# A change to a kernel

A Trainium2 kernel in Tile for eight cores. Each change is traced through the code before it is run; then its result is given, and at the end why.

## The inputs

From the reference program:

~~~python
kernel_name = 'mk_prb_d1_jaxref_r8_47fc06'
~~~

The reference program's inputs, by name, type and shape, before any split over the cores:

~~~text
L0_attn_hidden_states: bfloat16 [1, 1024, 256]
L0_attn_Wq_down: bfloat16 [64, 256]
L0_attn_bq_down: bfloat16 [64]
L0_attn_Wkv_down: bfloat16 [64, 256]
L0_attn_bkv_down: bfloat16 [64]
L0_attn_Wq_up: bfloat16 [128, 64]
L0_attn_bq_up: bfloat16 [128]
L0_attn_Wk_up: bfloat16 [128, 64]
L0_attn_bk_up: bfloat16 [128]
L0_attn_Wv_up: bfloat16 [256, 64]
L0_attn_bv_up: bfloat16 [256]
L0_attn_Wo: bfloat16 [256, 256]
L0_attn_bo: bfloat16 [256]
L0_ffn_router_w: bfloat16 [8, 256]
L0_ffn_gate_up_proj: bfloat16 [8, 256, 1024]
L0_ffn_down_proj: bfloat16 [8, 512, 256]
L0_ffn_shared_gate_w: bfloat16 [256, 512]
L0_ffn_shared_up_w: bfloat16 [256, 512]
L0_ffn_shared_down_w: bfloat16 [512, 256]
~~~

## The kernel

This version passes the check below.

~~~python
import numpy as np
import ml_dtypes
from contextlib import ExitStack
import concourse.bass as bass
import concourse.tile as tile
from concourse import mybir
BF = mybir.dt.bfloat16
F32 = mybir.dt.float32
ALU = mybir.AluOpType
ACT = mybir.ActivationFunctionType
AX = mybir.AxisListType
ENG = mybir.EngineType
bf16 = ml_dtypes.bfloat16
P = 128
NT = 8
H = 256
CAP = 64
SHIFT = 50.0
def input_shard_spec():
    return {}
def _consts():
    ident = np.eye(P, dtype=np.float32)
    tri = np.triu(np.ones((P, P), np.float32), 1)
    iota = np.broadcast_to(np.arange(256, dtype=np.float32), (P, 256))
    cpc = np.concatenate([tri, iota], 1).astype(bf16)
    inv = 1.0 / 10000.0 ** (np.arange(0, 64, 2, dtype=np.float64) / 64)
    inv = np.concatenate([inv, inv])
    tok = (np.arange(P)[None, :] * NT + np.arange(NT)[:, None]).astype(np.float64)
    ang = tok[None] * inv[:, None, None]
    c, s = np.cos(ang), np.sin(ang)
    rk = np.zeros((P, 2, NT, P), np.float32)
    for h in range(4):
        r = slice(32 * h, 32 * h + 16)
        r2 = slice(32 * h + 16, 32 * h + 32)
        d = slice(16 * h, 16 * h + 16)
        rk[r, 0], rk[r2, 0] = c[d], s[d]
        rk[r, 1], rk[r2, 1] = s[d], c[d]
    ct, sn = c.transpose(2, 1, 0), s.transpose(2, 1, 0)
    rq = np.stack([ct, sn, sn, ct], 2)
    return ident.astype(bf16), cpc, rk.astype(bf16), np.ascontiguousarray(rq).astype(bf16)
def kernel(tc, ins, outs):
    nc = tc.nc
    x_d = ins["L0_attn_hidden_states"]
    out = outs[0]
    id_np, cpc_np, rk_np, rq_np = _consts()
    id_d = nc.inline_tensor(id_np, name="identc")
    cpc_d = nc.inline_tensor(cpc_np, name="cpc")
    rk_d = nc.inline_tensor(rk_np, name="ropek")
    rq_d = nc.inline_tensor(rq_np, name="ropeq")
    eio_d = nc.inline_tensor(np.tile(np.arange(8, dtype=np.float32), (P, 2)), name="eiota")
    hof_d = nc.inline_tensor(np.array([[0.0], [256.0]], np.float32), name="halfoff")
    with ExitStack() as st:
        sb = st.enter_context(tc.sbuf_pool(name="sb", bufs=1))
        wk = st.enter_context(tc.sbuf_pool(name="wk", bufs=2))
        th_pool = st.enter_context(tc.sbuf_pool(name="thp", bufs=4))
        pt_pool = st.enter_context(tc.sbuf_pool(name="ptp", bufs=16))
        sc_ps = st.enter_context(tc.psum_pool(name="scps", bufs=2))
        ms_ps = st.enter_context(tc.psum_pool(name="msps", bufs=3))
        av_ps = st.enter_context(tc.psum_pool(name="avps", bufs=1))
        def T(shape, dt, name):
            return sb.tile(shape, dt, name=name)
        def ms(shape, dt, name):
            return ms_ps.tile(shape, dt, tag="ms", name=name)
        def flat(t):
            return t[:].rearrange("p a b -> p (a b)")
        V, A, G, PE = nc.vector, nc.scalar, nc.gpsimd, nc.tensor
        xap = x_d[0].rearrange("(p t) h -> p t h", t=NT)
        main = tc.block(schedule_with_timeline_sim=True)
        main.__enter__()
        x_sb = T([P, NT, H], BF, "x_sb")
        identt = T([P, P], BF, "ident_sb")
        ident = identt[:]
        cpc = T([P, 384], BF, "cpc_sb")
        tri, iota = cpc[:, 0:128], cpc[:, 128:384]
        ones = T([P, P], BF, "ones")
        warm = T([P, 512], BF, "warm")
        nhalf = T([P, 6], F32, "nhalf")
        dum = T([P, 2], F32, "dum")
        floor = T([1, 512], BF, "floor")
        V.memset(warm[:], 0.0)
        V.memset(dum[:], 0.0)
        V.memset(floor[:], 0.0)
        V.memset(floor[:, 0:272].rearrange("o (h d) -> o h d", d=17)[:, :, 16:17], 1e-36)
        V.memset(nhalf[:], -0.5)
        V.memset(ones[:], 1.0)
        qz = T([P, 2, 4, 2, 16], BF, "qz")
        V.memset(qz[:], 0.0)
        wu = T([P, 4, 64], BF, "wu")
        wdn = T([64, 2, H], BF, "wdn")
        bur = T([1, 2, P], BF, "bur")
        bdn = T([64, 2], BF, "bdn")
        bup = T([P, 2], BF, "bup")
        A.dma_start(out=identt[:], in_=id_d[:, :])
        A.dma_start(out=x_sb[:, 0:2, :], in_=xap[:, 0:2, :])
        A.dma_start(out=wdn[:, 0, :], in_=ins["L0_attn_Wkv_down"][:, :])
        G.dma_start(out=wu[:, 0, :], in_=ins["L0_attn_Wk_up"][:, :])
        G.dma_start(out=wu[:, 3, :], in_=ins["L0_attn_Wq_up"][:, :])
        G.dma_start(out=bdn[:, 1:2], in_=ins["L0_attn_bq_down"][:].unsqueeze(1))
        G.dma_start(out=bur[:, 1, :], in_=ins["L0_attn_bq_up"].rearrange("(o d) -> o d", o=1))
        G.dma_start(out=wu[:, 1:3, :], in_=ins["L0_attn_Wv_up"].rearrange("(c p) l -> p c l", p=P))
        pid = nc.sync.partition_id()
        half = pid % 2
        par = (pid + 9 - half * 2) % 8
        xm = T([P, 2, H], BF, "xm")
        x_own = xm[:, 0, :]
        nc.sync.dma_start(out=xm[:, 0:1, :], in_=xap[:, bass.ds(pid, 1), :])
        nc.sync.dma_start(out=wdn[:, 1, :], in_=ins["L0_attn_Wq_down"][:, :])
        A.activation(dum[:, 1:2], dum[:, 0:1], ACT.Exp)
        vaug = T([P, NT, 16, 17], BF, "vaug")
        V.memset(vaug[:, :, :, 16:17], 1.0)
        nc.sync.dma_start(out=bdn[:, 0:1], in_=ins["L0_attn_bkv_down"][:].unsqueeze(1))
        nc.sync.dma_start(out=bur[:, 0, :], in_=ins["L0_attn_bk_up"].rearrange("(o d) -> o d", o=1))
        nc.sync.dma_start(out=x_sb[:, 2:4, :], in_=xap[:, 2:4, :])
        nc.sync.dma_start(out=x_sb[:, 4:8, :], in_=xap[:, 4:8, :])
        ropeq = T([P, 4, 64], BF, "ropeq")
        rope = T([P, 2, NT * P], BF, "rope")
        nc.sync.dma_start(out=xm[:, 1:2, :], in_=xap[:, bass.ds(par, 1), :])
        wr = T([8, H], BF, "wr")
        nc.sync.dma_start(out=wr[:], in_=ins["L0_ffn_router_w"][:, :])
        nc.sync.dma_start(out=cpc[:], in_=cpc_d[:, :])
        eiota = T([P, 2, 8], F32, "eiota_sb")
        nc.sync.dma_start(out=flat(eiota), in_=eio_d[:, :])
        hof = T([P, 1], F32, "hof")
        nc.sync.dma_start(out=hof[:], in_=hof_d[bass.ds(half, 1), :].partition_broadcast(P))
        nc.sync.dma_start(out=ropeq[:].unsqueeze(1), in_=rq_d[:, bass.ds(pid, 1), :, :])
        nc.sync.dma_start(out=rope[:], in_=rk_d.rearrange("p a t q -> p a (t q)"))
        wg = [T([P, 2, 1024], BF, f"wg{e}") for e in range(4)]
        wd = [T([P, 4, H], BF, f"wd{e}") for e in range(4)]
        wsd = T([P, 4, H], BF, "wsd")
        wo = T([P, 2, H], BF, "wo")
        bo = T([1, H], BF, "bo")
        wsg = T([P, 2, 2, 512], BF, "wsg")
        nc.sync.dma_start(out=bup[:], in_=ins["L0_attn_bv_up"].rearrange("(c p) -> p c", p=P))
        nc.sync.dma_start(out=bo[:], in_=ins["L0_attn_bo"].rearrange("(o d) -> o d", o=1))
        for e in range(4):
            nc.sync.dma_start(
                out=wg[e][:],
                in_=ins["L0_ffn_gate_up_proj"].rearrange("e (c p) f -> p (e c) f", p=P)[
                    :, bass.ds(half * 8 + e * 2, 2), :
                ],
            )
        for e in range(4):
            nc.sync.dma_start(
                out=wd[e][:],
                in_=ins["L0_ffn_down_proj"].rearrange("e (c p) h -> p (e c) h", p=P)[
                    :, bass.ds(half * 16 + e * 4, 4), :
                ],
            )
        nc.sync.dma_start(out=wo[:], in_=ins["L0_attn_Wo"].rearrange("(c p) i -> p c i", p=P))
        nc.sync.dma_start(
            out=wsg[:, :, 0, :], in_=ins["L0_ffn_shared_gate_w"].rearrange("(c p) f -> p c f", p=P)
        )
        nc.sync.dma_start(
            out=wsg[:, :, 1, :], in_=ins["L0_ffn_shared_up_w"].rearrange("(c p) f -> p c f", p=P)
        )
        nc.sync.dma_start(
            out=wsd[:], in_=ins["L0_ffn_shared_down_w"].rearrange("(c p) h -> p c h", p=P)
        )
        vpid = nc.vector.partition_id()
        vpar = (vpid + 9 - (vpid % 2) * 2) % 8
        order = ExitStack()
        acc = av_ps.tile([P, 512], F32, tag="av", name="acc")
        av1 = acc[:, 0:136].rearrange("p (h d) -> p h d", d=17)
        av2 = acc[:, 136:272].rearrange("p (h d) -> p h d", d=17)
        lgp = acc[:, 272:296].rearrange("p (a b) -> p a b", a=3)
        cum = acc[:, 296:320].rearrange("p (a b) -> p a b", a=3)
        okp = acc[0:1, 320:336]
        bvp = acc[:, 336:338]
        kc = acc[:, 338:339]
        def dummy(n, cols=512):
            for _ in range(n):
                PE.matmul(acc[:, 0:cols], lhsT=warm[:, 0:128], rhs=warm[:, 0:cols], start=True, stop=True)
        def filler(n, cols=128, gate=None):
            for _ in range(n):
                PE.matmul(
                    acc[:, 384 : 384 + cols], lhsT=warm[:, 0:128],
                    rhs=(warm if gate is None else gate)[:, 0:cols],
                    start=False, stop=False, skip_group_check=True,
                )
        def accum(dst, lhsT, rhs):
            PE.matmul(dst, lhsT=lhsT, rhs=rhs, start=False, stop=False, skip_group_check=True)
        stats = T([P, 10, 6], F32, "stats")
        mv = T([P, 10, 2], F32, "mv")
        rstd = T([P, 10], F32, "rstd")
        xn = T([P, 10, H], BF, "xn")
        def src(t):
            return x_sb[:, t, :] if t < 8 else xm[:, t - 8, :]
        def stat(t):
            V.bn_stats(stats[:, t, :], src(t))
        def rs(t0, n):
            for t in range(t0, t0 + n):
                V.bn_aggr(mv[:, t, :], stats[:, t, :])
            V.tensor_scalar(rstd[:, t0 : t0 + n], mv[:, t0 : t0 + n, 1], 1e-5, None, ALU.add)
            G.tensor_tensor(rstd[:, t0 : t0 + n], rstd[:, t0 : t0 + n], nhalf[:, 0:n], ALU.pow)
        def norm(t):
            V.tensor_scalar(
                xn[:, t, :], src(t), mv[:, t, 0:1], rstd[:, t : t + 1], ALU.subtract, ALU.mult
            )
        wT = T([64, 512], BF, "wT")
        wc = T([64, H], BF, "wc")
        wst = T([64, 2, 8], F32, "wst")
        kvE = T([P, 2, 384], BF, "kvE")
        qE = T([P, 2, P], BF, "qE")
        q1 = T([P, 2, P], BF, "q1")
        q2 = T([P, 2, P], BF, "q2")
        xT = T([P, NT, 2, P], BF, "xT")
        ktok = T([P, NT, P], BF, "ktok")
        kT = T([P, 3, NT * P], BF, "kT")
        wjunk = T([64, H], BF, "wjunk")
        def transp(p):
            xp = ms([P, 2, 2, P], BF, "xp")
            for k in range(2):
                for c in range(2):
                    PE.transpose(xp[:, k, c, :], x_sb[:, 2 * p + k, c * 128 : (c + 1) * 128], ident)
            return xp
        def rawT(b, tile_):
            for c in range(2):
                PE.transpose(tile_[:, c, :], xm[:, b, c * 128 : (c + 1) * 128], ident)
        kcol = T([P, 1], F32, "kcol")
        bkp = T([1, P], BF, "bkp")
        def kmm(t, dst, lo, hi):
            for c in range(2):
                PE.matmul(dst, lhsT=xT[:, t, c, :], rhs=kvE[:, c, lo:hi], start=c == 0, stop=c == 1)
        def kfin(p, src_ps):
            V.tensor_tensor(
                ktok[:, 2 * p : 2 * p + 2, :], src_ps,
                rstd[:, 2 * p : 2 * p + 2].unsqueeze(2).broadcast_to([P, 2, P]), ALU.mult,
            )
        def kqmm(p):
            kq = ms([P, 2, P], F32, "kq")
            for k in range(2):
                kmm(2 * p + k, kq[:, k, :], 0, 128)
            return kq[:]
        def kbackT(p):
            kp = ms([P, 256], BF, "kp")
            for k in range(2):
                PE.transpose(kp[:, k * 128 : (k + 1) * 128], ktok[:, 2 * p + k, :], ident)
            return kp
        def kTe(p, kp):
            V.tensor_scalar(kT[:, 0, p * 256 : (p + 1) * 256], kp[:], kcol[:], None, ALU.add)
        def vmm(p):
            vp = ms([P, 2, H], F32, "vp")
            for k in range(2):
                kmm(2 * p + k, vp[:, k, :], 128, 384)
            return vp
        def vev(p, vp, ks=(0, 1)):
            for k in ks:
                t = 2 * p + k
                src_ps = vp[:, k, :].rearrange("p (h d) -> p h d", d=16)
                V.tensor_scalar(vaug[:, t, :, 0:16], src_ps, rstd[:, t : t + 1], None, ALU.mult)
        order.enter_context(tc.manual_schedule(engines={ENG.PE, ENG.Activation, ENG.DVE}))
        dummy(6)
        stat(0)
        stat(1)
        stat(8)
        rs(8, 1)
        rs(0, 2)
        xp0 = transp(0)
        V.tensor_copy(xT[:, 0:2], xp0[:])
        A.activation(wjunk[:], wdn[:, 0, :], ACT.Copy, scale=-1.0 / H, accum_out=wst[:, 0, 0:1])
        A.activation(wc[:], wdn[:, 0, :], ACT.Identity, bias=wst[:, 0, 0:1])
        dummy(2, 128)
        wtp = ms([64, 256], BF, "wtp")
        PE.transpose(wtp[:, 0:128], wu[:, 0, :], ident)
        A.copy(
            wT[:, 0:128].rearrange("p (h a i) -> p a h i", h=4, a=2),
            wtp[:, 0:128].rearrange("p (a h i) -> p a h i", a=2, h=4),
        )
        dummy(4, 128)
        G.tensor_copy(
            bkp[:].rearrange("o (h a i) -> o a h i", h=4, a=2),
            bur[:, 0, :].rearrange("o (a h i) -> o a h i", a=2, h=4),
        )
        cb = sc_ps.tile([P, 2, 512], F32, tag="sc", name="cb")
        cb2 = sc_ps.tile([P, 2, 512], F32, tag="sc", name="cb2")
        for c in range(2):
            PE.matmul(
                cb[:, 0, c * 128 : (c + 1) * 128], lhsT=wc[:, c * 128 : (c + 1) * 128],
                rhs=wT[:, 0:128], start=True, stop=True,
            )
        V.tensor_copy(kvE[:, :, 0:128], cb[:, 0, 0:256].rearrange("p (c k) -> p c k", c=2))
        PE.transpose(wtp[:, 128:256], wu[:, 3, :], ident)
        A.copy(wT[:, 384:512], wtp[:, 128:256])
        PE.matmul(acc[:], lhsT=ones[0:1, :], rhs=floor[:], start=True, stop=False, skip_group_check=True)
        for c in range(2):
            PE.matmul(
                cb[:, 1, c * 128 : (c + 1) * 128], lhsT=wdn[:, 1, c * 128 : (c + 1) * 128],
                rhs=wT[:, 384:512], start=True, stop=True,
            )
        A.copy(qE[:], cb[:, 1, 0:256].rearrange("p (c k) -> p c k", c=2))
        norm(8)
        stat(2)
        stat(3)
        kfin(0, kqmm(0))
        rs(2, 2)
        stat(4)
        xop = ms([P, 2, P], BF, "xop")
        for c in range(2):
            PE.transpose(xop[:, c, :], xn[:, 8, c * 128 : (c + 1) * 128], ident)
        xoT = T([P, 2, P], BF, "xoT")
        A.copy(xoT[:], xop[:])
        accum(kc, wT[:, 0:128], bdn[:, 0:1])
        accum(kc, bkp[:], ones[0:1, 0:1])
        A.copy(kcol[:], kc)
        qp = cb2[:, 0, 0:128]
        PE.matmul(
            qp, lhsT=bdn[:, 1:2].broadcast_to([64, P]), rhs=wT[:, 384:512], start=True, stop=False
        )
        PE.matmul(qp, lhsT=ones[0:1, :], rhs=bur[:, 1, :], start=False, stop=False)
        xp1 = transp(1)
        for c in range(2):
            PE.matmul(qp, lhsT=xoT[:, c, :], rhs=qE[:, c, :], start=False, stop=c == 1)
        kp = kbackT(0)
        V.tensor_copy(
            qz[:, 0, :, 0, :], qp[:, 0:64].rearrange("p (h i) -> p h i", h=4)
        )
        A.copy(qz[:, 1, :, 1, :], qp[:, 64:128].rearrange("p (h i) -> p h i", h=4))
        V.tensor_scalar(kT[:, 0, 0:256], kp[:], kcol[:], None, ALU.add)
        V.tensor_copy(xT[:, 2:4], xp1[:])
        xp2 = transp(2)
        qzp = ms([P, 2, P], BF, "qzp")
        for v in range(2):
            PE.transpose(qzp[:, v, :], qz[:, v].rearrange("p h a i -> p (h a i)"), ident)
        A.copy(q1[:], qzp[:])
        A.copy(xT[:, 4:6], xp2[:])
        sps = {}
        def smm(i):
            ph, p, hp = i // 8, (i % 8) // 2, i % 2
            sp = sc_ps.tile([P, 2, 512], F32, tag="sc", name="sp")
            n = 512 if i < 6 else 256
            PE.matmul(sp[:, 0, 0:n], lhsT=warm[:, 0:128], rhs=warm[:, 0:n], start=True, stop=True)
            for k in range(2):
                ck = 2 * p + k
                cs = slice(ck * 128, (ck + 1) * 128)
                for g in range(1 if ph == 0 else 2):
                    for j in range(2):
                        r = slice(32 * (hp * 2 + j), 32 * (hp * 2 + j) + 32)
                        if ph == 0:
                            PE.matmul(
                                sp[:, j, k * 256 : (k + 1) * 256], lhsT=kT[r, 0, cs],
                                rhs=q1[r].rearrange("p g q -> p (g q)"), start=True, stop=True,
                            )
                        else:
                            PE.matmul(
                                sp[:, j, k * 256 + g * 128 : k * 256 + (g + 1) * 128],
                                lhsT=kT[r, 1 + g, cs], rhs=q2[r, g, :], start=True, stop=True,
                            )
            sps[i] = sp
        def scores(i):
            sp = sps.pop(i)
            pt = pt_pool.tile([P, 2, 2, 2, P], BF, name="pt")
            A.activation(
                pt[:].rearrange("p a b c d -> p (a b c d)"), sp[:].rearrange("p a b -> p (a b)"),
                ACT.Exp, scale=0.25, bias=-SHIFT,
            )
            return pt
        def avmm(i, pt, av):
            ph, p, hp = i // 8, (i % 8) // 2, i % 2
            for k in range(2):
                ck = 2 * p + k
                for j in range(2):
                    for g in range(2):
                        hh = g * 4 + hp * 2 + j
                        PE.matmul(
                            av[:, hh, :], lhsT=pt[:, j, k, g, :], rhs=vaug[:, ck, ph * 8 + hh, :],
                            start=False, stop=ck == 7, skip_group_check=True,
                        )
        an = T([P, 2, P], BF, "an")
        anT = T([P, 2, P], BF, "anT")
        ok = T([P, 16], BF, "ok")
        okc = T([P, 1], F32, "okc")
        flag = T([1, 1], mybir.dt.int32, "flag")
        def check(ph, av):
            u = wk.tile([P, 8], F32, name="u")
            V.tensor_scalar(u[:], av[:, :, 16], 1e36, okc[:], ALU.is_lt, ALU.mult)
            V.scalar_tensor_tensor(
                ok[:, ph * 8 : ph * 8 + 8], av[:, :, 16], 1e-30, u[:], ALU.is_gt, ALU.mult
            )
        def avnorm(ph, av):
            rc = wk.tile([P, 8], F32, name="rc")
            V.reciprocal(rc[:], av[:, :, 16])
            V.tensor_tensor(
                an[:, ph, :].rearrange("p (h d) -> p h d", d=16), av[:, :, 0:16],
                rc[:].unsqueeze(2).broadcast_to([P, 8, 16]), ALU.mult,
            )
        def glu(h_out, g_ps, u_ps, n, shp, part=2, th=None):
            if part != 1:
                th = th_pool.tile([P, 512], BF, name="th")
            a = wk.tile([P, 512], BF, name="ga")
            def v(t):
                return t[:, 0:n].rearrange("p (a b) -> p a b", b=shp)
            if part != 1:
                A.activation(v(th), g_ps, ACT.Tanh, scale=0.5)
            if part == 0:
                return th
            V.scalar_tensor_tensor(v(a), v(th), 1.0, g_ps, ALU.add, ALU.mult)
            V.scalar_tensor_tensor(h_out, v(a), 0.5, u_ps, ALU.mult, ALU.mult)
        def krope(g, lo, hi):
            G.tensor_tensor(kT[:, 1 + g, lo:hi], kT[:, 0, lo:hi], rope[:, g, lo:hi], ALU.mult)
        rt = T([P, 2, 4, 2, 16], BF, "rt")
        ta = T([P, 2, 64], BF, "ta")
        tb = T([P, 2, 64], BF, "tb")
        def qrope():
            for d, ab in ((ta, 0), (tb, 1)):
                G.tensor_tensor(
                    d[:].rearrange("p a (h i) -> p a h i", h=4),
                    qz[:, ab, :, ab, :].unsqueeze(1).broadcast_to([P, 2, 4, 16]),
                    ropeq[:, 2 * ab : 2 * ab + 2, :].rearrange("p a (h i) -> p a h i", h=4), ALU.mult,
                )
            def hv(t, k):
                return t[:, k, :].rearrange("p (h i) -> p h i", h=4)
            G.tensor_tensor(rt[:, 0, :, 0, :], hv(ta, 0), hv(tb, 0), ALU.subtract)
            G.tensor_tensor(rt[:, 0, :, 1, :], hv(tb, 0), hv(ta, 0), ALU.subtract)
            G.tensor_tensor(
                rt[:, 1], hv(ta, 1).unsqueeze(2).broadcast_to([P, 4, 2, 16]),
                hv(tb, 1).unsqueeze(2).broadcast_to([P, 4, 2, 16]), ALU.add,
            )
        def qback():
            qrp = ms([P, 2, P], BF, "qrp")
            for g in range(2):
                PE.transpose(qrp[:, g, :], rt[:, g].rearrange("p h a i -> p (h a i)"), ident)
            return qrp
        pts = {}
        kq1 = kqmm(1)
        smm(0)
        smm(1)
        pts[0] = scores(0)
        pts[1] = scores(1)
        stat(5)
        rs(4, 2)
        stat(6)
        kfin(1, kq1)
        kp1 = kbackT(1)
        xp = transp(3)
        stat(7)
        kTe(1, kp1)
        kq2 = kqmm(2)
        rs(6, 2)
        V.tensor_copy(xT[:, 6:8], xp[:])
        kfin(2, kq2)
        smm(2)
        pts[2] = scores(2)
        rtx = ms([P, 2, 264], BF, "rtx")
        for c in range(2):
            PE.transpose(rtx[:, c, 256:264], wr[:, c * 128 : (c + 1) * 128], ident[0:8, 0:8])
        for b in range(2):
            rawT(b, rtx[:, :, b * 128 : (b + 1) * 128])
        stat(9)
        xrT = T([P, 2, 264], BF, "xrT")
        V.tensor_copy(xrT[:], rtx[:])
        kp2 = kbackT(2)
        smm(3)
        kTe(2, kp2)
        kq3 = kqmm(3)
        rs(9, 1)
        kfin(3, kq3)
        for b in range(2):
            for c in range(2):
                accum(lgp[:, b, :], xrT[:, c, b * 128 : (b + 1) * 128], xrT[:, c, 256:264])
        for c in range(2):
            accum(lgp[:, 2, :], ones[:], xrT[:, c, 256:264])
        qrope()
        kp3 = kbackT(3)
        lg = T([P, 3, 8], F32, "lg")
        V.tensor_copy(lg[:], lgp)
        nl = T([P, 2, 8], F32, "nl")
        for b in range(2):
            V.scalar_tensor_tensor(
                nl[:, b, :], lg[:, 2, :], mv[:, 8 + b, 0:1], lg[:, b, :], ALU.mult, ALU.subtract
            )
        kTe(3, kp3)
        krope(0, 0, 512)
        krope(1, 0, 512)
        smm(4)
        wtv = ms([64, 256], BF, "wtv")
        PE.transpose(wtv[:, 0:128], wu[:, 1, :], ident)
        PE.transpose(wtv[:, 128:256], wu[:, 2, :], ident)
        A.copy(wT[:, 128:384], wtv[:])
        pts[3] = scores(3)
        mn = T([P, 2], F32, "mn")
        V.tensor_reduce(mn[:], nl[:], AX.X, ALU.min)
        rk = T([P, 2, 8], F32, "rk")
        V.tensor_tensor(rk[:], nl[:], mn[:].unsqueeze(2).broadcast_to([P, 2, 8]), ALU.is_gt)
        sco = T([P, 2], F32, "sco")
        V.tensor_tensor(sco[:], mn[:], rstd[:, 8:10], ALU.mult)
        V.scalar_tensor_tensor(rk[:], rk[:], 100.0, eiota[:], ALU.mult, ALU.add)
        idx = T([P, 2], F32, "idx")
        V.tensor_reduce(idx[:], rk[:], AX.X, ALU.min)
        sel = T([P, 2, 8], BF, "sel")
        V.tensor_tensor(sel[:], eiota[:], idx[:].unsqueeze(2).broadcast_to([P, 2, 8]), ALU.is_equal)
        vb = ms([P, 512], F32, "vb")
        for c in range(2):
            PE.matmul(
                vb[:, c * 256 : (c + 1) * 256], lhsT=wc[:, c * 128 : (c + 1) * 128],
                rhs=wT[:, 128:384], start=True, stop=True,
            )
        smm(5)
        A.copy(kvE[:, :, 128:384], vb[:].rearrange("p (c k) -> p c k", c=2))
        pts[4] = scores(4)
        A.activation(sco[:], sco[:], ACT.Tanh, scale=-0.5)
        pts[5] = scores(5)
        norm(9)
        for c in range(2):
            accum(bvp[:, c : c + 1], ident, bup[:, c : c + 1])
            accum(bvp[:, c : c + 1], wT[:, 128 + c * 128 : 256 + c * 128], bdn[:, 0:1])
        accum(cum[:, 0, :], tri, sel[:, 0, :])
        accum(cum[:, 1, :], tri, sel[:, 1, :])
        accum(cum[:, 1, :], ones[:], sel[:, 0, :])
        for b in range(2):
            accum(cum[:, 2, :], ones[:], sel[:, b, :])
        vp = vmm(0)
        smm(6)
        pts[6] = scores(6)
        cmx = T([P, 1], F32, "cmx")
        V.tensor_reduce(cmx[:], cum[:, 2, :], AX.X, ALU.max)
        V.tensor_scalar(okc[:], cmx[:], CAP + 0.5, None, ALU.is_lt)
        rnk = T([P, 2, 8], F32, "rnk")
        V.tensor_tensor(rnk[:], cum[:, 0:2, :], sel[:], ALU.mult)
        slot = T([P, 2], F32, "slot")
        V.tensor_reduce(slot[:], rnk[:], AX.X, ALU.add)
        V.scalar_tensor_tensor(slot[:], idx[:], float(CAP), slot[:], ALU.mult, ALU.add)
        V.tensor_scalar(slot[:], slot[:], hof[:], None, ALU.subtract)
        p0 = T([P, 2, 256], BF, "p0")
        for b in range(2):
            V.tensor_scalar(p0[:, b, :], iota, slot[:, b : b + 1], None, ALU.is_equal)
        bv = T([P, 2], BF, "bv")
        V.tensor_copy(bv[:], bvp)
        V.tensor_scalar(sco[:], sco[:], 0.5, 0.5, ALU.mult, ALU.add)
        xs = T([P, 2, H], BF, "xs")
        for b in range(2):
            V.tensor_scalar(xs[:, b, :], xn[:, 8 + b, :], sco[:, b : b + 1], None, ALU.mult)
        qrp = qback()
        krope(0, 512, 1024)
        krope(1, 512, 1024)
        xep = ms([P, 2, 256], F32, "xep")
        for c in range(2):
            for b in range(2):
                PE.matmul(
                    xep[:, c, :], lhsT=xs[:, b, c * 128 : (c + 1) * 128], rhs=p0[:, b, :],
                    start=b == 0, stop=b == 1,
                )
        V.tensor_copy(q2[:], qrp[:])
        vev(0, vp, (0,))
        smm(7)
        pts[7] = scores(7)
        xe = T([P, 2, 256], BF, "xe")
        V.tensor_copy(xe[:], xep[:])
        smm(8)
        vev(0, vp, (1,))
        hr = T([P, 4, 256], BF, "hr")
        def gmm(e):
            gu = ms([P, 2, 4, CAP], F32, "gu")
            for k in range(2):
                for f in range(4):
                    for c in range(2):
                        f0 = k * 512 + f * 128
                        PE.matmul(
                            gu[:, k, f, :], lhsT=wg[e][:, c, f0 : f0 + 128],
                            rhs=xe[:, c, e * CAP : (e + 1) * CAP], start=c == 0, stop=c == 1,
                            skip_group_check=True,
                        )
            return gu
        def gt(gu):
            return glu(None, gu[:, 0], gu[:, 1], 4 * CAP, CAP, 0)
        def gv(e, gu, th):
            glu(hr[:, :, e * CAP : (e + 1) * CAP], gu[:, 0], gu[:, 1], 4 * CAP, CAP, 1, th)
        gu0 = gmm(0)
        t0 = gt(gu0)
        smm(9)
        pts[8] = scores(8)
        gu1 = gmm(1)
        gv(0, gu0, t0)
        t1 = gt(gu1)
        avmm(0, pts[0], av1)
        smm(10)
        pts[9] = scores(9)
        gu2 = gmm(2)
        gv(1, gu1, t1)
        t2 = gt(gu2)
        smm(11)
        pts[10] = scores(10)
        gu3 = gmm(3)
        gv(2, gu2, t2)
        t3 = gt(gu3)
        avmm(1, pts[1], av1)
        vp = vmm(1)
        gv(3, gu3, t3)
        smm(12)
        pts[11] = scores(11)
        p0p = ms([P, 2, 2, P], BF, "p0p")
        for sl in range(2):
            for b in range(2):
                PE.transpose(p0p[:, sl, b, :], p0[:, b, sl * 128 : (sl + 1) * 128], ident)
        p0T = T([P, 2, 2, P], BF, "p0T")
        V.tensor_copy(p0T[:], p0p[:])
        vev(1, vp)
        avmm(2, pts[2], av1)
        ypp = ms([P, 2, H], F32, "ypp")
        y = T([P, 2, H], BF, "y")
        for sl in range(2):
            for f in range(4):
                for e in range(2):
                    ee = 2 * sl + e
                    PE.matmul(
                        ypp[64 * e : 64 * e + 64, sl, :], lhsT=hr[:, f, ee * CAP : (ee + 1) * CAP],
                        rhs=wd[ee][:, f, :], start=f == 0, stop=f == 3, skip_group_check=True,
                        tile_position=(0, 64 * e),
                    )
        smm(13)
        pts[12] = scores(12)
        V.tensor_copy(y[:], ypp[:])
        avmm(3, pts[3], av1)
        vp = vmm(2)
        yp = ms([P, H], F32, "yp")
        for sl in range(2):
            PE.matmul(yp[:], lhsT=p0T[:, sl, 1, :], rhs=y[:, sl, :], start=sl == 0, stop=sl == 1)
        ysend = T([P, H], BF, "ysend")
        V.tensor_copy(ysend[:], yp[:])
        yall = T([P, 8, H], BF, "yall")
        groups = [list(range(8))]
        with tc.collective(replica_groups=groups, shared_outs=[yall[:]], sems=1) as cc:
            inc = cc.remote_dma_broadcast_einops(
                yall[:], ysend[:], remote_sem=cc.sems[0], repeat="R p f -> S p R f"
            )
            cc.wait_inc(cc.sems[0], inc, acquire=[yall[:]])
        smm(14)
        pts[13] = scores(13)
        vev(2, vp)
        vp = vmm(3)
        vev(3, vp)
        avmm(4, pts[4], av1)
        avmm(5, pts[5], av1)
        woT = T([P, 2, H], BF, "woT")
        wop = ms([P, 2, H], BF, "wop")
        for c in range(2):
            for o in range(2):
                PE.transpose(wop[:, c, o * 128 : (o + 1) * 128], wo[:, o, c * 128 : (c + 1) * 128], ident)
        A.copy(woT[:], wop[:])
        smm(15)
        pts[14] = scores(14)
        sgp = ms([P, 4, P], F32, "sgp")
        sup = ms([P, 4, P], F32, "sup")
        for k, dst in ((0, sgp), (1, sup)):
            for f in range(4):
                for c in range(2):
                    PE.matmul(
                        dst[:, f, :], lhsT=wsg[:, c, k, f * 128 : (f + 1) * 128], rhs=xoT[:, c, :],
                        start=c == 0, stop=c == 1,
                    )
        hs = T([P, 4, P], BF, "hs")
        ths = glu(None, sgp[:], sup[:], 512, P, 0)
        pts[15] = scores(15)
        avmm(6, pts[6], av1)
        avmm(7, pts[7], av1)
        glu(hs[:], sgp[:], sup[:], 512, P, 1, ths)
        avnorm(0, av1)
        check(0, av1)
        rowp = ms([1, H], F32, "rowp")
        PE.matmul(rowp[:], lhsT=ones[0:1, 0:1], rhs=bo[:], start=True, stop=False)
        for c in range(2):
            PE.matmul(rowp[:], lhsT=bv[:, c : c + 1], rhs=woT[:, c, :], start=False, stop=c == 1)
        row = T([1, H], BF, "row")
        V.tensor_copy(row[:], rowp[:])
        atp = ms([P, P], BF, "atp")
        PE.transpose(atp[:], an[:, 0, :], ident)
        V.tensor_copy(anT[:, 0, :], atp[:])
        avmm(8, pts[8], av2)
        avmm(9, pts[9], av2)
        avmm(10, pts[10], av2)
        avmm(11, pts[11], av2)
        avmm(12, pts[12], av2)
        avmm(13, pts[13], av2)
        avmm(14, pts[14], av2)
        finp = ms([P, H], F32, "finp")
        fin = finp[:]
        PE.matmul(fin, lhsT=ones[0:1, :], rhs=row[:], start=True, stop=False, skip_group_check=True)
        for sl in range(2):
            accum(fin, p0T[:, sl, 0, :], y[:, sl, :])
        for f in range(4):
            accum(fin, hs[:, f, :], wsd[:, f, :])
        accum(fin, anT[:, 0, :], woT[:, 0, :])
        avmm(15, pts[15], av2)
        avnorm(1, av2)
        check(1, av2)
        accum(okp, ones[:, 0:1], ok[:])
        V.tensor_reduce(flag[:], okp, AX.X, ALU.min)
        atp = ms([P, P], BF, "atp")
        PE.transpose(atp[:], an[:, 1, :], ident)
        V.tensor_copy(anT[:, 1, :], atp[:])
        PE.matmul(fin, lhsT=anT[:, 1, :], rhs=woT[:, 1, :], start=False, stop=True, skip_group_check=True)
        def safe_path():
            for ph in range(2):
                for hh in range(8):
                    g, h = hh // 4, hh % 4
                    r = slice(32 * h, 32 * h + 32)
                    sp = sc_ps.tile([P, 2, 512], F32, tag="sc", name="fsp")
                    for k in range(2):
                        PE.matmul(
                            sp[:, k, :], lhsT=q1[r, g, :] if ph == 0 else q2[r, g, :],
                            rhs=kT[r, 0 if ph == 0 else 1 + g, k * 512 : (k + 1) * 512],
                            start=True, stop=True,
                        )
                    m = wk.tile([P, 1], F32, name="fm")
                    V.tensor_reduce(m[:], flat(sp), AX.X, ALU.max)
                    V.tensor_scalar(m[:], m[:], -0.25, None, ALU.mult)
                    fp = wk.tile([P, 8, P], BF, name="fp")
                    A.activation(flat(fp), flat(sp), ACT.Exp, scale=0.25, bias=m[:])
                    tp = ms([P, 8, P], BF, "ftp")
                    for t in range(NT):
                        PE.transpose(tp[:, t, :], fp[:, t, :], ident)
                    fpT = wk.tile([P, 8, P], BF, name="fpT")
                    V.tensor_copy(fpT[:], tp[:])
                    fav = ms([P, 17], F32, "fav")
                    for t in range(NT):
                        PE.matmul(
                            fav[:], lhsT=fpT[:, t, :], rhs=vaug[:, t, ph * 8 + hh, :],
                            start=t == 0, stop=t == 7,
                        )
                    rc = wk.tile([P, 1], F32, name="frc")
                    V.reciprocal(rc[:], fav[:, 16:17])
                    V.tensor_scalar(
                        an[:, ph, hh * 16 : (hh + 1) * 16], fav[:, 0:16], rc[:], None, ALU.mult
                    )
            fo = ms([P, H], F32, "fo")
            PE.matmul(fo[:], lhsT=ones[0:1, :], rhs=row[:], start=True, stop=False)
            for f in range(4):
                PE.matmul(fo[:], lhsT=hs[:, f, :], rhs=wsd[:, f, :], start=False, stop=False)
            for ph in range(2):
                fat = ms([P, P], BF, "fat")
                PE.transpose(fat[:], an[:, ph, :], ident)
                V.tensor_copy(anT[:, ph, :], fat[:])
                PE.matmul(fo[:], lhsT=anT[:, ph, :], rhs=woT[:, ph, :], start=False, stop=False)
            ss = wk.tile([P, 8], F32, name="fss")
            V.tensor_scalar(ss[:], sel[:, 0, :], sco[:, 0:1], None, ALU.mult)
            for e in range(8):
                nc.sync.dma_start(
                    out=wg[e % 4][:],
                    in_=ins["L0_ffn_gate_up_proj"][e].rearrange("(c p) f -> p c f", p=P),
                )
                nc.sync.dma_start(
                    out=wd[e % 4][:],
                    in_=ins["L0_ffn_down_proj"][e].rearrange("(c p) h -> p c h", p=P),
                )
                fx = wk.tile([P, H], BF, name="fx")
                V.tensor_scalar(fx[:], xn[:, 8, :], ss[:, e : e + 1], None, ALU.mult)
                fxp = ms([P, 2, P], BF, "fxp")
                for c in range(2):
                    PE.transpose(fxp[:, c, :], fx[:, c * 128 : (c + 1) * 128], ident)
                fxT = wk.tile([P, 2, P], BF, name="fxT")
                V.tensor_copy(fxT[:], fxp[:])
                gu = sc_ps.tile([P, 2, 4, P], F32, tag="sc", name="fgu")
                for k in range(2):
                    for f in range(4):
                        for c in range(2):
                            f0 = k * 512 + f * 128
                            PE.matmul(
                                gu[:, k, f, :], lhsT=wg[e % 4][:, c, f0 : f0 + 128],
                                rhs=fxT[:, c, :], start=c == 0, stop=c == 1,
                            )
                fh = wk.tile([P, 4, P], BF, name="fh")
                glu(fh[:], gu[:, 0], gu[:, 1], 512, P)
                for f in range(4):
                    PE.matmul(
                        fo[:], lhsT=fh[:, f, :], rhs=wd[e % 4][:, f, :], start=False,
                        stop=e == 7 and f == 3,
                    )
            V.tensor_tensor(res[:], fo[:], x_own, ALU.add)
        xr = T([P, H], F32, "xr")
        V.tensor_tensor(xr[:].unsqueeze(1), yall[:, bass.ds(vpar, 1), :], xm[:, 0:1, :], ALU.add)
        res = T([P, H], BF, "res")
        V.tensor_tensor(res[:], fin, xr[:], ALU.add)
        order.close()
        main.__exit__(None, None, None)
        good = nc.values_load(flag[0:1, 0:1])
        with tc.If(good < P, preferred_fallthrough_block=False):
            safe_path()
        gat = T([P, 8, H], BF, "gat")
        with tc.collective(replica_groups=groups, shared_outs=[gat[:]], sems=1) as cc:
            inc = cc.remote_dma_broadcast_einops(
                gat[:], res[:], remote_sem=cc.sems[0], repeat="R p f -> S p R f"
            )
            cc.wait_inc(cc.sems[0], inc, acquire=[gat[:]])
        nc.sync.dma_start(out=out[0].rearrange("(p t) h -> p t h", t=NT), in_=gat[:])
~~~

## The check

Each version is built for the chip and then run in the instruction-level simulator with its race detector on. The run must end, and the outputs must be finite and agree with the reference within bounds. A version can fail by a data race, a semaphore race, a deadlock, NaN or inf, wrong values, a read of memory that it has not written, or a refusal by the build. The simulator fills memory that was never written with NaN and refuses most reads of bytes that still belong to an earlier tile. Tile gives a tile its slot at its first write; tiles of one tag take their slots in the order in which the code first writes them, while other ready work may be reordered; a deadlock over slots is found when the kernel is built.

## Change 1, to the kernel above

~~~diff
--- before.py
+++ after.py
@@ -248,7 +248,7 @@
                 t = 2 * p + k
                 src_ps = vp[:, k, :].rearrange("p (h d) -> p h d", d=16)
                 V.tensor_scalar(vaug[:, t, :, 0:16], src_ps, rstd[:, t : t + 1], None, ALU.mult)
-        order.enter_context(tc.manual_schedule(engines={ENG.PE, ENG.Activation, ENG.DVE}))
+        order.enter_context(tc.manual_schedule(engines={ENG.PE, ENG.Activation, ENG.DVE, ENG.Pool}))
         dummy(6)
         stat(0)
         stat(1)
@@ -299,9 +299,13 @@
             PE.transpose(xop[:, c, :], xn[:, 8, c * 128 : (c + 1) * 128], ident)
         xoT = T([P, 2, P], BF, "xoT")
         A.copy(xoT[:], xop[:])
+        wtv = ms([64, 256], BF, "wtv")
+        PE.transpose(wtv[:, 0:128], wu[:, 1, :], ident)
+        PE.transpose(wtv[:, 128:256], wu[:, 2, :], ident)
         accum(kc, wT[:, 0:128], bdn[:, 0:1])
         accum(kc, bkp[:], ones[0:1, 0:1])
         A.copy(kcol[:], kc)
+        A.copy(wT[:, 128:384], wtv[:])
         qp = cb2[:, 0, 0:128]
         PE.matmul(
             qp, lhsT=bdn[:, 1:2].broadcast_to([64, P]), rhs=wT[:, 384:512], start=True, stop=False
@@ -317,6 +321,13 @@
         A.copy(qz[:, 1, :, 1, :], qp[:, 64:128].rearrange("p (h i) -> p h i", h=4))
         V.tensor_scalar(kT[:, 0, 0:256], kp[:], kcol[:], None, ALU.add)
         V.tensor_copy(xT[:, 2:4], xp1[:])
+        vb = ms([P, 512], F32, "vb")
+        for c in range(2):
+            PE.matmul(
+                vb[:, c * 256 : (c + 1) * 256], lhsT=wc[:, c * 128 : (c + 1) * 128],
+                rhs=wT[:, 128:384], start=True, stop=True,
+            )
+        A.copy(kvE[:, :, 128:384], vb[:].rearrange("p (c k) -> p c k", c=2))
         xp2 = transp(2)
         qzp = ms([P, 2, P], BF, "qzp")
         for v in range(2):
@@ -327,7 +338,7 @@
         def smm(i):
             ph, p, hp = i // 8, (i % 8) // 2, i % 2
             sp = sc_ps.tile([P, 2, 512], F32, tag="sc", name="sp")
-            n = 512 if i < 6 else 256
+            n = 512 if i < 14 else 256
             PE.matmul(sp[:, 0, 0:n], lhsT=warm[:, 0:128], rhs=warm[:, 0:n], start=True, stop=True)
             for k in range(2):
                 ck = 2 * p + k
@@ -423,21 +434,21 @@
         pts = {}
         kq1 = kqmm(1)
         smm(0)
+        pts[0] = scores(0)
+        qrope()
+        stat(5)
+        kfin(1, kq1)
+        stat(6)
+        kp1 = kbackT(1)
         smm(1)
-        pts[0] = scores(0)
         pts[1] = scores(1)
-        stat(5)
-        rs(4, 2)
-        stat(6)
-        kfin(1, kq1)
-        kp1 = kbackT(1)
         xp = transp(3)
+        kTe(1, kp1)
         stat(7)
-        kTe(1, kp1)
         kq2 = kqmm(2)
-        rs(6, 2)
+        rs(4, 4)
+        krope(0, 0, 512)
         V.tensor_copy(xT[:, 6:8], xp[:])
-        kfin(2, kq2)
         smm(2)
         pts[2] = scores(2)
         rtx = ms([P, 2, 264], BF, "rtx")
@@ -445,22 +456,24 @@
             PE.transpose(rtx[:, c, 256:264], wr[:, c * 128 : (c + 1) * 128], ident[0:8, 0:8])
         for b in range(2):
             rawT(b, rtx[:, :, b * 128 : (b + 1) * 128])
-        stat(9)
         xrT = T([P, 2, 264], BF, "xrT")
         V.tensor_copy(xrT[:], rtx[:])
+        kq3 = kqmm(3)
+        smm(3)
+        kfin(2, kq2)
+        stat(9)
         kp2 = kbackT(2)
-        smm(3)
-        kTe(2, kp2)
-        kq3 = kqmm(3)
-        rs(9, 1)
-        kfin(3, kq3)
+        pts[3] = scores(3)
         for b in range(2):
             for c in range(2):
                 accum(lgp[:, b, :], xrT[:, c, b * 128 : (b + 1) * 128], xrT[:, c, 256:264])
         for c in range(2):
             accum(lgp[:, 2, :], ones[:], xrT[:, c, 256:264])
-        qrope()
-        kp3 = kbackT(3)
+        kTe(2, kp2)
+        kfin(3, kq3)
+        smm(4)
+        rs(9, 1)
+        krope(1, 0, 512)
         lg = T([P, 3, 8], F32, "lg")
         V.tensor_copy(lg[:], lgp)
         nl = T([P, 2, 8], F32, "nl")
@@ -468,15 +481,10 @@
             V.scalar_tensor_tensor(
                 nl[:, b, :], lg[:, 2, :], mv[:, 8 + b, 0:1], lg[:, b, :], ALU.mult, ALU.subtract
             )
+        kp3 = kbackT(3)
+        pts[4] = scores(4)
         kTe(3, kp3)
-        krope(0, 0, 512)
-        krope(1, 0, 512)
-        smm(4)
-        wtv = ms([64, 256], BF, "wtv")
-        PE.transpose(wtv[:, 0:128], wu[:, 1, :], ident)
-        PE.transpose(wtv[:, 128:256], wu[:, 2, :], ident)
-        A.copy(wT[:, 128:384], wtv[:])
-        pts[3] = scores(3)
+        smm(5)
         mn = T([P, 2], F32, "mn")
         V.tensor_reduce(mn[:], nl[:], AX.X, ALU.min)
         rk = T([P, 2, 8], F32, "rk")
@@ -488,18 +496,9 @@
         V.tensor_reduce(idx[:], rk[:], AX.X, ALU.min)
         sel = T([P, 2, 8], BF, "sel")
         V.tensor_tensor(sel[:], eiota[:], idx[:].unsqueeze(2).broadcast_to([P, 2, 8]), ALU.is_equal)
-        vb = ms([P, 512], F32, "vb")
-        for c in range(2):
-            PE.matmul(
-                vb[:, c * 256 : (c + 1) * 256], lhsT=wc[:, c * 128 : (c + 1) * 128],
-                rhs=wT[:, 128:384], start=True, stop=True,
-            )
-        smm(5)
-        A.copy(kvE[:, :, 128:384], vb[:].rearrange("p (c k) -> p c k", c=2))
-        pts[4] = scores(4)
+        vp = vmm(0)
         A.activation(sco[:], sco[:], ACT.Tanh, scale=-0.5)
         pts[5] = scores(5)
-        norm(9)
         for c in range(2):
             accum(bvp[:, c : c + 1], ident, bup[:, c : c + 1])
             accum(bvp[:, c : c + 1], wT[:, 128 + c * 128 : 256 + c * 128], bdn[:, 0:1])
@@ -508,7 +507,7 @@
         accum(cum[:, 1, :], ones[:], sel[:, 0, :])
         for b in range(2):
             accum(cum[:, 2, :], ones[:], sel[:, b, :])
-        vp = vmm(0)
+        norm(9)
         smm(6)
         pts[6] = scores(6)
         cmx = T([P, 1], F32, "cmx")
@@ -523,15 +522,20 @@
         p0 = T([P, 2, 256], BF, "p0")
         for b in range(2):
             V.tensor_scalar(p0[:, b, :], iota, slot[:, b : b + 1], None, ALU.is_equal)
-        bv = T([P, 2], BF, "bv")
-        V.tensor_copy(bv[:], bvp)
         V.tensor_scalar(sco[:], sco[:], 0.5, 0.5, ALU.mult, ALU.add)
         xs = T([P, 2, H], BF, "xs")
         for b in range(2):
             V.tensor_scalar(xs[:, b, :], xn[:, 8 + b, :], sco[:, b : b + 1], None, ALU.mult)
+        bv = T([P, 2], BF, "bv")
+        V.tensor_copy(bv[:], bvp)
         qrp = qback()
         krope(0, 512, 1024)
         krope(1, 512, 1024)
+        smm(7)
+        pts[7] = scores(7)
+        V.tensor_copy(q2[:], qrp[:])
+        vev(0, vp, (0,))
+        smm(8)
         xep = ms([P, 2, 256], F32, "xep")
         for c in range(2):
             for b in range(2):
@@ -539,13 +543,9 @@
                     xep[:, c, :], lhsT=xs[:, b, c * 128 : (c + 1) * 128], rhs=p0[:, b, :],
                     start=b == 0, stop=b == 1,
                 )
-        V.tensor_copy(q2[:], qrp[:])
-        vev(0, vp, (0,))
-        smm(7)
-        pts[7] = scores(7)
         xe = T([P, 2, 256], BF, "xe")
         V.tensor_copy(xe[:], xep[:])
-        smm(8)
+        pts[8] = scores(8)
         vev(0, vp, (1,))
         hr = T([P, 4, 256], BF, "hr")
         def gmm(e):
@@ -564,37 +564,44 @@
             return glu(None, gu[:, 0], gu[:, 1], 4 * CAP, CAP, 0)
         def gv(e, gu, th):
             glu(hr[:, :, e * CAP : (e + 1) * CAP], gu[:, 0], gu[:, 1], 4 * CAP, CAP, 1, th)
+        smm(9)
         gu0 = gmm(0)
         t0 = gt(gu0)
-        smm(9)
-        pts[8] = scores(8)
+        pts[9] = scores(9)
+        smm(10)
         gu1 = gmm(1)
         gv(0, gu0, t0)
         t1 = gt(gu1)
-        avmm(0, pts[0], av1)
-        smm(10)
-        pts[9] = scores(9)
         gu2 = gmm(2)
         gv(1, gu1, t1)
         t2 = gt(gu2)
+        pts[10] = scores(10)
         smm(11)
-        pts[10] = scores(10)
         gu3 = gmm(3)
         gv(2, gu2, t2)
         t3 = gt(gu3)
+        avmm(0, pts[0], av1)
         avmm(1, pts[1], av1)
+        pts[11] = scores(11)
+        smm(12)
+        pts[12] = scores(12)
         vp = vmm(1)
         gv(3, gu3, t3)
-        smm(12)
-        pts[11] = scores(11)
+        vev(1, vp)
         p0p = ms([P, 2, 2, P], BF, "p0p")
         for sl in range(2):
             for b in range(2):
                 PE.transpose(p0p[:, sl, b, :], p0[:, b, sl * 128 : (sl + 1) * 128], ident)
         p0T = T([P, 2, 2, P], BF, "p0T")
         V.tensor_copy(p0T[:], p0p[:])
-        vev(1, vp)
-        avmm(2, pts[2], av1)
+        smm(13)
+        woT = T([P, 2, H], BF, "woT")
+        wop = ms([P, 2, H], BF, "wop")
+        for c in range(2):
+            for o in range(2):
+                PE.transpose(wop[:, c, o * 128 : (o + 1) * 128], wo[:, o, c * 128 : (c + 1) * 128], ident)
+        A.copy(woT[:], wop[:])
+        pts[13] = scores(13)
         ypp = ms([P, 2, H], F32, "ypp")
         y = T([P, 2, H], BF, "y")
         for sl in range(2):
@@ -606,11 +613,12 @@
                         rhs=wd[ee][:, f, :], start=f == 0, stop=f == 3, skip_group_check=True,
                         tile_position=(0, 64 * e),
                     )
-        smm(13)
-        pts[12] = scores(12)
         V.tensor_copy(y[:], ypp[:])
+        smm(14)
+        pts[14] = scores(14)
+        vp = vmm(2)
+        avmm(2, pts[2], av1)
         avmm(3, pts[3], av1)
-        vp = vmm(2)
         yp = ms([P, H], F32, "yp")
         for sl in range(2):
             PE.matmul(yp[:], lhsT=p0T[:, sl, 1, :], rhs=y[:, sl, :], start=sl == 0, stop=sl == 1)
@@ -623,21 +631,9 @@
                 yall[:], ysend[:], remote_sem=cc.sems[0], repeat="R p f -> S p R f"
             )
             cc.wait_inc(cc.sems[0], inc, acquire=[yall[:]])
-        smm(14)
-        pts[13] = scores(13)
         vev(2, vp)
         vp = vmm(3)
-        vev(3, vp)
-        avmm(4, pts[4], av1)
-        avmm(5, pts[5], av1)
-        woT = T([P, 2, H], BF, "woT")
-        wop = ms([P, 2, H], BF, "wop")
-        for c in range(2):
-            for o in range(2):
-                PE.transpose(wop[:, c, o * 128 : (o + 1) * 128], wo[:, o, c * 128 : (c + 1) * 128], ident)
-        A.copy(woT[:], wop[:])
         smm(15)
-        pts[14] = scores(14)
         sgp = ms([P, 4, P], F32, "sgp")
         sup = ms([P, 4, P], F32, "sup")
         for k, dst in ((0, sgp), (1, sup)):
@@ -649,10 +645,12 @@
                     )
         hs = T([P, 4, P], BF, "hs")
         ths = glu(None, sgp[:], sup[:], 512, P, 0)
+        vev(3, vp)
         pts[15] = scores(15)
+        avmm(4, pts[4], av1)
+        avmm(5, pts[5], av1)
         avmm(6, pts[6], av1)
         avmm(7, pts[7], av1)
-        glu(hs[:], sgp[:], sup[:], 512, P, 1, ths)
         avnorm(0, av1)
         check(0, av1)
         rowp = ms([1, H], F32, "rowp")
@@ -661,9 +659,7 @@
             PE.matmul(rowp[:], lhsT=bv[:, c : c + 1], rhs=woT[:, c, :], start=False, stop=c == 1)
         row = T([1, H], BF, "row")
         V.tensor_copy(row[:], rowp[:])
-        atp = ms([P, P], BF, "atp")
-        PE.transpose(atp[:], an[:, 0, :], ident)
-        V.tensor_copy(anT[:, 0, :], atp[:])
+        glu(hs[:], sgp[:], sup[:], 512, P, 1, ths)
         avmm(8, pts[8], av2)
         avmm(9, pts[9], av2)
         avmm(10, pts[10], av2)
@@ -671,6 +667,9 @@
         avmm(12, pts[12], av2)
         avmm(13, pts[13], av2)
         avmm(14, pts[14], av2)
+        atp = ms([P, P], BF, "atp")
+        PE.transpose(atp[:], an[:, 0, :], ident)
+        V.tensor_copy(anT[:, 0, :], atp[:])
         finp = ms([P, H], F32, "finp")
         fin = finp[:]
         PE.matmul(fin, lhsT=ones[0:1, :], rhs=row[:], start=True, stop=False, skip_group_check=True)
~~~

### Trace

1. Hunks in order.
   - `manual_schedule` gains `ENG.Pool`.
   - `wtv` (tag ms) and its copy into `wT[:, 128:384]` move up beside `kc`.
   - `vb` (ms) and the copy into `kvE[:, :, 128:384]` move up before `xp2`.
   - `smm` warm width: 512 for i < 14.
   - The k pipeline is reordered: `qrope` earlier, `rs(4, 2)` and `rs(6, 2)` become `rs(4, 4)`, and `krope`, `smm`, `scores`, `kfin` and `stat(9)` move.
   - `vmm(0)`, `norm(9)`, `bv`, `smm(7)`, `smm(8)` and `xep` are reordered.
   - The expert loop, `avmm`, `vev`, `woT`/`wop`, `vmm(2)`, the second half of the shared `glu`, and the first `atp` move.

2. Pool in program order: is there a cycle? Its in-order work is `rs(8,1)`, `rs(0,2)`, the `bkp` copy, `rs(2,2)`, `qrope`, `rs(4,4)`, `krope(0,0,512)`, `rs(9,1)`, `krope(1,0,512)`, and the two later `krope` calls. `qrope` waits for `qz` and the `ropeq` DMA, both issued earlier. `krope(0, 0, 512)` needs `kT[:, 0, 0:512]`, written by the first kT write and `kTe(1, kp1)`, both above it. Every wait points backward. How the collective's own instructions meet a manual Pool order is not printed; its place in the text is after all this Pool work.

3. `rs(4, 4)`: operand widths and sources. `nhalf` is `[P, 6]` and `nhalf[:, 0:4]` fits. Stats 4 to 7 come from `stat(4)` (early), 5, 6 and 7, all above. `kfin(1)` reads `rstd[2:4]` from `rs(2, 2)`. `kfin(2)` and `kfin(3)` follow `rs(4, 4)`. `norm(9)`, `nl` and `sco` follow `rs(9, 1)`, which follows `stat(9)`. GpSimd reads only SBUF here. Closed.

4. Does early `vb` read written bytes? `wc` and `wT[:, 128:384]` are written by ScalarE above; `wu[:, 1:3]` comes by DMA. `vmm(0)` reads `kvE` after its copy, and `bvp` reads `wT` later. Closed.

5. Do scores read finished k? `smm(2)` follows `kTe(1)`, `smm(4)` follows `kTe(2, kp2)`, and `smm(6)` follows `kTe(3, kp3)`. `smm(8)` needs `q2`, whose copy stands two lines above, and `kT[:, 1:3, 0:256]`, written by both first-half `krope` calls. `smm(12)` needs columns 512 and up, from the later calls. Each `kbackT(p)` follows `kfin(p)`, and `kqmm(3)` follows the `xT[:, 6:8]` copy.

6. sc slots, two of them. `cb` and `cb2` end with the `qE` and `qz` copies. Then smm0, scores0, smm1, scores1, smm2 and so on: `smm(4)` follows `scores(3)`, `smm(9)` follows `scores(8)`, `smm(11)` follows `scores(10)`, and `smm(15)` follows `scores(14)`. No third tile is ever live.

7. ms slots, three of them, counted live in text order.
   - Start: `wtv` follows `xop`'s last read; `xp1` and `kp` make two; `vb` alone; `xp2` and `qzp` make two.
   - Middle: `kp1` with `xp`; `xp` with `kq2`; `kq2` with `rtx`; `kq2` with `kq3`; `kq3` with `kp2`; then `vp` with `qrp`, and `vp` with `xep`.
   - Experts: `gu0`/`gu1`, `gu1`/`gu2`, `gu2`/`gu3`, `gu3`/`vp`.
   - End: `vp3`, `sgp` and `sup` are three. `rowp` comes next while `sgp` and `sup` still wait for the delayed `glu`. Does it find a slot? `vev(3, vp)` stands before it and frees `vp3`. The next tile, `atp`, follows both the `row` copy and that `glu`.
   
   Rotation in strict order also works: `rowp` falls on `vp3`'s slot.

8. Other pools. `ptp` holds 16 for 16 scores. `thp` holds 4; `ths` is the fifth, after `gv(0, gu0, t0)`. Names: `vp` is rebound by `vmm(2)` after `vev(1, vp)` and by `vmm(3)` after `vev(2, vp)`. `woT` is written before `rowp` and `fin`.

9. `avmm` and `vaug`. `avmm(0)` follows both halves of `vev(0)`, `avmm(2)` follows `vev(1)`, `avmm(4)` follows `vev(2)`, and `avmm(6)` follows `vev(3)`. All reads are of written chunks.

10. PSUM bits. The wider warm matmul covers `sp[:, 0, 0:512]`; does its zero region hurt anything? The Trainium skill says a first matmul clears bits of its whole bank, not its data. The later score matmuls all start and overwrite every column of both banks without accumulating. In `acc`, the `floor` matmul remains the only start after the `dummy` calls, so reordered `accum` calls still add to set bits. Reads of `acc` (`lg`, `bv`, `cmx`) follow their sums, and Tile serializes two engines on one bank. Closed.

11. Weighing. No operand is read before its text-order writer, and no slot waits on a later release. The riskiest new access is `rowp` beside live `sgp` and `sup`, closed by `vev(3, vp)`. What remains is the unseen handling of the collective under a manual Pool order. The forecast is a pass.

Verdict before the run: it passes the check (chance of passing: 86 in 100).

### Result

The version passed the check.

## Why change 1 passed

A near version read memory that it had not written, or went out of bounds:

~~~text
concourse.bass_interp.WorkerFailure: Worker process crashed during simulation: 1 (exit code 1), 2 (exit code 1), 3 (exit code 1), 4 (exit code 1), 5 (exit code 1), 6 (exit code 1), 7 (exit code 1), 8 (exit code 1)
Worker 1 raised RuntimeError: Attempt to read data for sbuf tensor mv_199 (id: 40) accessed memory that's uninitialized
(The other workers' errors are in this exception's `raised`, and on stderr.)
~~~

From that version to this one:

~~~diff
--- before.py
+++ after.py
@@ -473,4 +473,6 @@
         kfin(3, kq3)
         smm(4)
+        rs(9, 1)
+        krope(1, 0, 512)
         lg = T([P, 3, 8], F32, "lg")
         V.tensor_copy(lg[:], lgp)
@@ -480,6 +482,4 @@
                 nl[:, b, :], lg[:, 2, :], mv[:, 8 + b, 0:1], lg[:, b, :], ALU.mult, ALU.subtract
             )
-        rs(9, 1)
-        krope(1, 0, 512)
         kp3 = kbackT(3)
         pts[4] = scores(4)
~~~

The place most easily broken is the mean of the paired block. The `nl` loop reads `mv[:, 8 + b, 0:1]`, so at `b = 1` it reads `mv[:, 9, 0:1]`. The only writer of those bytes is `V.bn_aggr(mv[:, t, :], stats[:, t, :])` inside `rs(9, 1)`, which in turn needs `stat(9)`.

In this version `stat(9)` comes first, then `rs(9, 1)` directly after `smm(4)`, then the `nl` loop. The writer precedes the reader in program order, so Tile records the dependency.

The near version issued `rs(9, 1)` after the loop. Its message names `mv_199` as uninitialized. It names no instruction, but the read of column 9 at `b = 1` is the only read of `mv` in that version issued before its writer; column 8 was already filled by `rs(8, 1)`. `krope(1, 0, 512)` only travels along: it touches neither `mv` nor `stats`.

The deciding rule comes from the code and the message: a read placed in the code before its only writer runs ahead of that write, and here it finds never-written memory. The unchanged kernel was protected by calling `rs(9, 1)` before `kfin(3, kq3)`, well ahead of `nl`.

On a chip. No chip run of this version is shown, and a pass in the simulator leaves that open.

The trace in hindsight. The forecast was right. Step 3 decided the point that broke the near version: "`norm(9)`, `nl` and `sco` follow `rs(9, 1)`, which follows `stat(9)`." It holds against the code, though it dealt with the risk in one clause and named the `rowp` slot as riskiest instead. 

Steps 2 and 11 left open how the collective behaves under a manual Pool order, which rested on lines not printed. The pass settles that doubt for this check; `cc.wait_inc` by default executes nothing and holds no engine.

To carry over. When statistics calls move in a manually ordered DVE stream, check each column of the statistics tile separately: the `bn_aggr` that writes a column must be issued before the first instruction that reads it, even if other columns are already filled.
